# A change to a kernel

A Trainium2 kernel in raw Bass. Each change is traced through the code before it is run; then its result is given, and at the end why.

## The inputs

From the reference program:

~~~python
kernel_name = 'mk_lm_tower_d1_tok_ids2048_r4_6b1248'
_drawn_inputs = setup_inputs
def setup_inputs(seed: int=0):
    np.random.seed(seed)
    _w = jnp.asarray
    def _rec_inputs():
        import jax
        import jax.numpy as jnp
        _rk = jax.random.key(seed)
        x = jax.random.randint(jax.random.fold_in(_rk, 1), (4, 1024), 0, 168, jnp.int32)
        return x
    x = _rec_inputs()
    def _L0_tok_setup():
        import jax, jax.numpy as jnp
        import numpy as np
        NUM_SLOTS = 168
        NUM_CATS = 512
        BATCH, SEQ = (128, 200)
        key = jax.random.key(seed)
        k1, k2 = jax.random.split(key)
        inputs_hour = jax.random.randint(k1, (BATCH, SEQ), 0, NUM_SLOTS)
        catid_time_matrix = jax.random.normal(k2, (NUM_SLOTS, NUM_CATS), dtype=jnp.float32)
        return {'inputs_hour': inputs_hour, 'catid_time_matrix': catid_time_matrix}
    _L0_tok_all = _L0_tok_setup()
    _L0_tok_in = {k: v for k, v in _L0_tok_all.items() if k in ('catid_time_matrix',)}
    del _L0_tok_all
    def _L0_attn_setup():
        import jax, jax.numpy as jnp
        import numpy as np
        import math
        NUM_HEADS = 16
        key = jax.random.key(seed)
        ks = jax.random.split(key, 5)
        B, S, D = (2, 512, 512)
        scale = 1.0 / math.sqrt(D)
        return {'x': jax.random.normal(ks[0], (B, S, D), dtype=jnp.float32), 'Wq': jax.random.normal(ks[1], (D, D), dtype=jnp.float32) * scale, 'Wk': jax.random.normal(ks[2], (D, D), dtype=jnp.float32) * scale, 'Wv': jax.random.normal(ks[3], (D, D), dtype=jnp.float32) * scale, 'Wp': jax.random.normal(ks[4], (D, D), dtype=jnp.float32) * scale}
    _L0_attn_all = _L0_attn_setup()
    _L0_attn_in = {k: v for k, v in _L0_attn_all.items() if k in ('Wq', 'Wk', 'Wv', 'Wp')}
    del _L0_attn_all
    def _L0_ffn_setup():
        import jax, jax.numpy as jnp
        import numpy as np
        B, S, D_IN, D_OUT = (4, 512, 512, 512)
        EPS = 1e-10
        key = jax.random.key(seed)
        kx, kw, kb = jax.random.split(key, 3)
        x = jax.random.normal(kx, (B, S, D_IN), dtype=jnp.float32)
        weight = jax.random.normal(kw, (D_OUT, D_IN), dtype=jnp.float32) * 0.02
        bias = jax.random.normal(kb, (D_OUT,), dtype=jnp.float32) * 0.02
        return {'x': x, 'weight': weight, 'bias': bias}
    _L0_ffn_all = _L0_ffn_setup()
    _L0_ffn_in = {k: v for k, v in _L0_ffn_all.items() if k in ('weight', 'bias')}
    del _L0_ffn_all
    return {'x': x, 'L0_tok_catid_time_matrix': _L0_tok_in['catid_time_matrix'], 'L0_attn_Wq': _L0_attn_in['Wq'], 'L0_attn_Wk': _L0_attn_in['Wk'], 'L0_attn_Wv': _L0_attn_in['Wv'], 'L0_attn_Wp': _L0_attn_in['Wp'], 'L0_ffn_weight': _L0_ffn_in['weight'], 'L0_ffn_bias': _L0_ffn_in['bias']}
def setup_inputs(seed=0):
    import zlib
    import numpy as np
    out = dict(_drawn_inputs(seed))
    spreads = {}
    factors = {}
    for name, (base, spread) in spreads.items():
        noise = np.random.default_rng([zlib.crc32(name.encode()), seed]).standard_normal(out[name].shape)
        drawn = base * np.exp(spread * noise) if base else spread * noise
        out[name] = jnp.asarray(drawn.astype(out[name].dtype))
    for name, factor in factors.items():
        out[name] = (out[name] * factor).astype(out[name].dtype)
    return out
~~~

## The kernel

This version passes the check below. Parts that the changes do not touch are left out, as marked.

~~~python
from contextlib import ExitStack
import concourse.bass as bass
from concourse import mybir
ALU = mybir.AluOpType
ACT = mybir.ActivationFunctionType
AX = mybir.AxisListType
F32 = mybir.dt.float32
F16 = mybir.dt.float16
BF16 = mybir.dt.bfloat16
I32 = mybir.dt.int32
U32 = mybir.dt.uint32
ABSMAX = bass.bass_isa.ReduceOp.absmax
RADD = bass.bass_isa.ReduceOp.add
P = 128
LN_EPS = 1e-5
QUANT_EPS = 1e-10
NEG = -1e30
EXPONENT = 0x7F800000
X_SCALE = 1024.0
def lm_tower_kernel(nc, ids, table, wq_t, wk_t, wv_t, wp_t, wf_t, bias, out, probs_dram):
    B, S = ids.shape
    T, D = table.shape
    H = 16
    HD = D // H
    TB = T - P
    NT = B * S // P
    TPB = S // P
    PAIRS = NT // 2
    KC = D // P
    HG = 3
    NG = -(-H // HG)
    SLOTS = 2 * NG
    UH = 4
    GU = H // UH
# ... lines 35 to 37 left out
    LW, LT, LA = 1, 3, 4
    O_AT = (LA + NG - 1, LA + NG + 1)
    OT_AT = O_AT[1] + 1
    OL_AT = OT_AT + 1
    H_AT = {OL_AT + 1: range(0, 6), OL_AT + 2: range(6, 12)}
    N_AT = OL_AT + 3
    ST_AT = N_AT + 1
    XN_AT = ST_AT + 1
    XT_AT = XN_AT + 1
    XL_AT = XT_AT + 1
    Y_AT = {XL_AT + 1: range(0, 2), XL_AT + 2: range(2, 8)}
    B_AT = XL_AT + 1
    OUT_AT = XL_AT + 3
    BY_DVE = (5,)
    WP_AT, WF_AT = (0, 6), (0, 8)
    MASK_AT = ((1, 0), (1, 2), (2, 0))
    COUNTS_AHEAD = 12
    G_AT = (7, 10, 11, 11)
    PEELED = 3
    INV_SQRT = float(HD) ** -0.5
    ctx = ExitStack()
    with ctx:
        def sb(name, shape, dt):
            return ctx.enter_context(nc.sbuf_tensor(name, shape, dt))
        def sem(name):
            return ctx.enter_context(nc.semaphore(name))
        def pb(name):
            return ctx.enter_context(nc.psum_tensor(name, [P, 512], F32))
        tbl = sb("tbl", [P, 2, D], F32)
        wq = sb("wq", [P, KC, D], F32)
        wk = sb("wk", [P, KC, D], F32)
        wv = sb("wv", [P, KC, D], F32)
        wp = sb("wp", [P, KC, D], F32)
# ... lines 71 to 91 left out
        amax = sb("amax", [P, 4, 2], F32)
# ... lines 93 to 97 left out
        up = sb("up", [P, 4], F32)
# ... lines 99 to 103 left out
        khi = sb("khi", [P, KC, T], F16)
        klo = sb("klo", [P, KC, T], F16)
        kstack = sb("kstack", [P, H, T], F16)
        v_a = sb("v_a", [P, H, V1], F32)
        v_b = sb("v_b", [TB, H, V1], F32)
        v_rest = sb("v_rest", [HG * TB, NG, HG * V1], F32)
        wp_s = wq
        packed = ids_row[:].bitcast(F16).rearrange("p (w c n) -> p w c n", w=4, c=KC)
        wp_hi, wp_lo, wneg, wtern = (packed[:, i] for i in range(4))
        wabs = sb("wabs", [P, 1], F32)
        wsum = sb("wsum", [P, 1], F32)
        thr = sb("thr", [P, 4], F32)
        oh_row = sb("oh_row", [P, 2, B * S], F16)
# ... lines 117 to 121 left out
        NW, NWT = 3, 3
# ... lines 123 to 126 left out
        W = sb("W", [P, NW, HG, T], F32)
        WC = sb("WC", [P, NW, HG * T], F32)
        WT = sb("WT", [P, NWT, 4, P], F32)
# ... lines 130 to 133 left out
        o_hi, o_lo, x_hi, x_lo = (parts[:, i] for i in range(4))
# ... lines 135 to 144 left out
        sc = [pb("sc0"), pb("sc1")]
        ring = [pb("ring0"), pb("ring1")]
        av = [pb("av0"), pb("av1")]
        tl = [pb("tl0"), pb("tl1")]
        s_tbl, s_ids_row, s_ids_col, s_bias = sem("tbl_in"), sem("ids_row_in"), sem("ids_col_in"), sem("bias_in")
        s_wq, s_wk, s_wv, s_wp, s_wf = (sem(f"w{n}_in") for n in "qkvpf")
        s_const, s_zero, s_nmax, s_exp0, s_rsum = (sem(n) for n in ("const_set", "zero_set", "nmax_set", "exp0_done", "rsum_set"))
        s_probs, s_pdram, s_st0, s_var0, s_rstd0, s_lnt = (sem(n) for n in ("probs_set", "probs_stored", "st0_set", "var0_set", "rstd0_set", "lnt_set"))
        s_lntt_ps, s_lntt, s_q_ps, s_k_ps, s_v_ps = (sem(n) for n in ("lntT_psum", "lntT_set", "q_psum", "k_psum", "v_psum"))
        s_amax, s_gmax, s_kmax, s_up, s_downs, s_down = (sem(n) for n in ("amax_set", "gmax_set", "kmax_set", "up_set", "downs_set", "down_set"))
        s_qs, s_qhi, s_qlo = (sem(n) for n in ("qs_set", "qhi_set", "qlo_set"))
        s_ks, s_khi, s_klo, s_kst = (sem(n) for n in ("ks_set", "khi_set", "klo_set", "kstack_in"))
        s_va, s_vb, s_vrest = (sem(n) for n in ("va_set", "vb_set", "vrest_in"))
        s_wps, s_wphi, s_wplo = (sem(n) for n in ("wps_set", "wphi_set", "wplo_set"))
        s_wabs, s_wsum, s_thr, s_wneg, s_wtern = (sem(n) for n in ("wabs_set", "wsum_set", "thr_set", "wneg_set", "wtern_set"))
        s_ohrow, s_ohcol, s_ohsum, s_cnt_ps, s_cnt, s_mask = (sem(n) for n in ("ohrow_set", "ohcol_set", "ohsum_set", "count_psum", "count_set", "mask_set"))
        s_ring_in, s_ring_out = sem("ring_filled"), sem("ring_evacuated")
        s_score, s_nb, s_e = (sem(n) for n in ("scores_ready", "shift_ready", "exp_ready"))
        s_wpool, s_wdve = sem("weighted_by_pool"), sem("weighted_by_dve")
        s_q4 = [sem(f"q4_in{u}") for u in range(GU)]
        s_av, s_now, s_mnow = sem("attended"), sem("count_now_set"), sem("mask_now_set")
        s_rden, s_o, s_ot, s_ohi, s_olo = (sem(n) for n in ("rden_set", "o_ready", "oT_psum", "ohi_ready", "olo_ready"))
        s_h, s_h2, s_st, s_mv, s_vs, s_rstd, s_h2b = (sem(n) for n in ("h_psum", "h2_ready", "stats_ready", "meanvar_ready", "varscaled", "rstd_ready", "h2b_ready"))
        s_xn, s_xt, s_xhi, s_xlo, s_y, s_out = (sem(n) for n in ("xn_ready", "xT_psum", "xhi_ready", "xlo_ready", "y_psum", "out_ready"))
# ... lines 169 to 171 left out
        ids_flat = ids.rearrange("b s -> (b s)")
        def known(p):
            return p.__class__ is int
        def group_behind(p, j, lag):
            back = (j - lag) // SLOTS
            q, jj = p + back, (j - lag) % SLOTS
            if known(p) and not 0 <= q < PAIRS:
                return None
            return q, jj
        def tile_behind(p, j, at):
            if (j - at) % NG:
                return None
            d = (j - at) // NG
            q, s = p + d // 2, d % 2
            if known(p) and not 0 <= q < PAIRS:
                return None
            return q, s
        def gkey(p, j, more=0):
            return p * SLOTS + (j + more)
        def nkey(p, s, more=0):
            return p * 2 + (s + more)
        def wait(eng, s, value):
            if not known(value) or value > 0:
                eng.wait_ge(s, value)
        assert all(G_AT[u] > NG + (UH * u + UH - 1) // HG - 1 for u in range(GU))
        def units_after(j):
            return [u for u in range(GU) if G_AT[u] == j]
        def by_dve(jj):
            return jj % NG in BY_DVE
        DVE_SLOTS = [jj for jj in range(SLOTS) if by_dve(jj)]
        POOL_SLOTS = [jj for jj in range(SLOTS) if not by_dve(jj)]
        def wait_weighted(eng, q, jj):
            if by_dve(jj):
                eng.wait_ge(s_wdve, (q * len(DVE_SLOTS) + (DVE_SLOTS.index(jj) + 1)) * 2)
            else:
                eng.wait_ge(s_wpool, (q * len(POOL_SLOTS) + (POOL_SLOTS.index(jj) + 1)) * 2)
# ... lines 208 to 211 left out
        PER_PAIR = len(uses)
        def ring_index(p, kind, i):
            if known(p) and p < 0:
                return i
            at = uses.index((kind, i))
            if known(p) and p >= PAIRS - 1:
                lost = (GU if p == PAIRS else 0) + sum(k == "g" for k, _ in uses[:at]) * (p == PAIRS - 1)
                return GU - LT + PER_PAIR * p + at - lost
            return p * PER_PAIR + (GU - LT + at)
        def ring_bank(kind, i):
            return (GU - LT + uses.index((kind, i))) % 2
        def ring_of_group(p, j):
            return ring_index(p + (j + LT) // SLOTS, "t", (j + LT) % SLOTS)
        assert PER_PAIR % 2 == 0
        def bank_at(p, kind, i):
            if known(p):
                return ring[ring_index(p, kind, i) % 2]
            return ring[ring_bank(kind, i)]
        def weight(eng, ops, q, jj, c, done):
            n = len(heads[jj % NG])
            eng.wait_ge(s_e, gkey(q, jj, 1))
            if not known(q) or gkey(q, jj) >= NW:
                eng.wait_ge(s_ring_in, ring_of_group(q + (jj - NW) // SLOTS, (jj - NW) % SLOTS) + 1)
            w = W[:, jj % NW, 0:n, :]
            wide = WC[:, jj % NW, 0:n * P].rearrange("p (a t) -> p a t", a=n)
            rest = WC[:, jj % NW, n * P:n * T].rearrange("p (a t) -> p a t", a=n)
            ops.tensor_tensor(wide, w[:, :, 0:P], c[:, :, 0:P].to_broadcast([P, n, P]), ALU.mult).then_inc(done, 1)
            ops.tensor_tensor(rest, w[:, :, P:T], c[:, :, P:T].to_broadcast([P, n, TB]), ALU.mult).then_inc(done, 1)
        block = ctx.enter_context(nc.Block())
        @block.sync
        def _(sp):
            sp.dma_start(tbl[:, 0, :], table[0:P, :]).then_inc(s_tbl, 16)
            sp.dma_start(tbl[0:TB, 1, :], table[P:T, :]).then_inc(s_tbl, 16)
            sp.dma_start(ids_col[:], ids_flat.rearrange("(n p) -> p n", p=P), allow_slow_non_contiguous=True).then_inc(s_ids_col, 16)
            sp.dma_start(wk[:], wk_t.rearrange("(c p) n -> p c n", p=P)).then_inc(s_wk, 16)
            sp.dma_start(ids_row[:], ids_flat.rearrange("(a n) -> a n", a=1).to_broadcast([P, B * S])).then_inc(s_ids_row, 16)
            sp.dma_start(wq[:], wq_t.rearrange("(c p) n -> p c n", p=P)).then_inc(s_wq, 16)
            sp.dma_start(wv[:], wv_t.rearrange("(c p) n -> p c n", p=P)).then_inc(s_wv, 16)
            sp.wait_ge(s_probs, 2)
            sp.dma_start(probs_rows[0:P, :], probs[:, 0, :]).then_inc(s_pdram, 16)
            sp.dma_start(probs_rows[P:T, :], probs[0:TB, 1, :]).then_inc(s_pdram, 16)
            sp.dma_start(wp[:], wp_t.rearrange("(c p) n -> p c n", p=P)).then_inc(s_wp, 16)
            sp.dma_start(wf[:], wf_t.rearrange("(c p) n -> p c n", p=P)).then_inc(s_wf, 16)
            sp.dma_start(bias_b[:], bias.rearrange("(a d) -> a d", a=1).to_broadcast([P, D])).then_inc(s_bias, 16)
            sp.wait_ge(s_khi, 1)
            for r in (0, 1):
                for a in range(4):
                    sp.dma_start(kstack[HD * r:HD * r + HD, a::4, :], khi[HD * a:HD * a + HD, :, :]).then_inc(s_kst, 16)
            sp.wait_ge(s_klo, 1)
            for r in (2, 3):
                for a in range(4):
                    sp.dma_start(kstack[HD * r:HD * r + HD, a::4, :], klo[HD * a:HD * a + HD, :, :]).then_inc(s_kst, 16)
            sp.wait_ge(s_vb, 2)
            sp.wait_ge(s_zero, 2)
            for a in range(HG):
                n = len(range(a, H, HG))
                sp.dma_start(v_rest[TB * a:TB * a + TB, 0:n, V1 * a:V1 * a + V1], v_b[:, a::HG, :]).then_inc(s_vrest, 16)
            def spread(p, u):
                for odd in range(2):
                    for half in range(2):
                        sp.dma_start(q4[64 * half:64 * half + 64, UH * u + odd:UH * u + UH:2, :],
                                     qx[64 * odd:64 * odd + 64, u, :, :]).then_inc(s_q4[u], 16)
            for u in range(GU):
                sp.wait_ge(s_ring_out, u + 1)
                spread(0, u)
            def body(p):
                for j in range(SLOTS):
                    if not known(p) or p < PAIRS - 1:
                        for u in units_after(j):
                            sp.wait_ge(s_ring_out, ring_index(p, "g", u) + 1)
                            spread(p, u)
                    if (t := tile_behind(p, j, OUT_AT)) is not None:
                        q, s = t
                        sp.wait_ge(s_out, nkey(q, s, 1))
                        sp.dma_start(out_rows[bass.ds(q * (2 * P) + s * P, P), :], y[:, s, :]).then_inc(s_store[s], 16)
            for p in range(PEELED):
                body(p)
            with sp.Fori(PEELED, PAIRS - 1) as p:
                body(p)
            body(PAIRS - 1)
            body(PAIRS)
            body(PAIRS + 1)
            for s in range(2):
                sp.wait_ge(s_store[s], 16 * PAIRS)
        @block.gpsimd
        def _(pool):
# ... lines 298 to 302 left out
            nc.gpsimd.memset(ident16[:], 0.0).then_inc(s_const, 1)
            nc.gpsimd.memset(tri[:], 1.0).then_inc(s_const, 1)
            nc.gpsimd.memset(neg_half[:], -0.5).then_inc(s_const, 1)
            pool.wait_ge(s_const, 6)
            nc.gpsimd.affine_select(out=ident[:], in_=ident[:], compare_op=ALU.not_equal, fill=1.0, base=0,
                                    pattern=[[-1, P]], channel_multiplier=1).then_inc(s_const, 1)
            nc.gpsimd.affine_select(out=ident16[:], in_=ident16[:], compare_op=ALU.not_equal, fill=1.0, base=0,
                                    pattern=[[-1, P]], channel_multiplier=1).then_inc(s_const, 1)
            nc.gpsimd.affine_select(out=tri[:], in_=tri[:], compare_op=ALU.is_ge, fill=0.0, base=0,
                                    pattern=[[1, P]], channel_multiplier=-1).then_inc(s_const, 1)
            nc.gpsimd.memset(ones16[:], 1.0).then_inc(s_const, 1)
            nc.gpsimd.memset(amax[:], 0.0).then_inc(s_zero, 1)
            nc.gpsimd.memset(v_rest[:], 0.0).then_inc(s_zero, 1)
            nc.gpsimd.memset(qstack[:, 1], 0.0).then_inc(s_zero, 1)
            pool.wait_ge(s_var0, 2)
            nc.gpsimd.tensor_tensor(rstd0[:, 0:1], var0[:, 0:1], neg_half[:, 0:1], ALU.pow).then_inc(s_rstd0, 1)
            nc.gpsimd.tensor_tensor(rstd0[0:TB, 1:2], var0[0:TB, 1:2], neg_half[0:TB, 0:1], ALU.pow).then_inc(s_rstd0, 1)
            pool.wait_ge(s_ids_col, 16)
            def fetch_ids(q, s):
                nc.gpsimd.tensor_copy(prow_id[:, s:s + 1], ids_col[:, bass.ds(q * 2 + s, 1)]).then_inc(s_pid, 1)
            def fetch(s):
                nc.gpsimd.indirect_dma_start(
                    prow[:, s, :], None, probs_rows[:, :],
                    bass.IndirectOffsetOnAxis(prow_id[:, s:s + 1].bitcast(U32), 0)).then_inc(s_prow[s], 16)
            for s in range(2):
                fetch_ids(0, s)
            pool.wait_ge(s_pdram, 32)
            pool.wait_ge(s_pid, 2)
            for s in range(2):
                fetch(s)
            for i, (w0, w1) in enumerate(((0, 2), (2, 4))):
                pool.wait_ge(s_amax, (4, 7)[i])
                nc.gpsimd.partition_all_reduce(gmax[:, w0:w1, :].rearrange("p a b -> p (a b)"),
                                               amax[:, w0:w1, :].rearrange("p a b -> p (a b)"), P, ABSMAX).then_inc(s_gmax, 1)
            pool.wait_ge(s_wabs, 1)
            nc.gpsimd.partition_all_reduce(wsum[:], wabs[:], P, RADD).then_inc(s_wsum, 1)
            pool.wait_ge(s_cnt, NT)
            pool.wait_ge(s_bias, 16)
            def body(p):
                for j in range(SLOTS):
                    if (t := group_behind(p, j, LW)) is not None and not by_dve(j - LW):
                        q, jj = t
                        if jj % NG == 0:
                            pool.wait_ge(s_now, nkey(q, jj // NG, 1))
                        weight(pool, nc.gpsimd, q, jj, count_now[:, jj // NG:jj // NG + 1, :], s_wpool)
                    if (t := tile_behind(p, j, ST_AT)) is not None:
                        q, s = t
                        pool.wait_ge(s_vs, nkey(q, s, 1))
                        wait(pool, s_xn, nkey(q, s, -1))
                        nc.gpsimd.tensor_tensor(rstd[:, s:s + 1], vs[:, s:s + 1], neg_half[:, 0:1],
                                                ALU.pow).then_inc(s_rstd, 1)
                    if (t := tile_behind(p, j, B_AT)) is not None:
                        q, s = t
                        more = not known(q) or q < PAIRS - 1
                        pool.wait_ge(s_h2, nkey(q, s, 1))
                        if more:
                            fetch_ids(q + 1, s)
                        wait(pool, s_out, nkey(q, s, -1))
                        if more:
                            pool.wait_ge(s_pid, nkey(q, s, 3))
                        nc.gpsimd.tensor_tensor(h2b[:, s, :], h2[:, s, :], bias_b[:], ALU.add).then_inc(s_h2b, 1)
                        if more:
                            fetch(s)
# ... lines 366 to 373 left out
        def _(act):
            for c, n in ((0, P), (1, TB)):
                act.wait_ge(s_nmax, c + 1)
                nc.scalar.activation(probs[0:n, c, :], tbl[0:n, c, :], ACT.Exp, bias=nmax[0:n, c:c + 1],
                                     accum_out=esum[0:n, c:c + 1]).then_inc(s_exp0, 1)
            for half in range(2):
                act.wait_ge(s_lntt_ps, half + 1)
                nc.scalar.copy(lnt_t[:, 2 * half:2 * half + 2, :],
                               tl[half][:, 0:2 * T].rearrange("p (c t) -> p c t", t=T)).then_inc(s_lntt, 1)
            def evacuate_counts(e):
                act.wait_ge(s_cnt_ps, e + 1)
                for b in range(2):
                    nc.scalar.copy(count[:, (2 * (e % 2) + b) * TPB + e // 2, :],
                                   tl[e % 2][:, b * T:b * T + T]).then_inc(s_cnt, 1)
            for e in range(COUNTS_AHEAD):
                evacuate_counts(e)
            act.wait_ge(s_zero, 3)
            for kc, n in ((0, P), (1, TB)):
                act.wait_ge(s_qs, kc + 1)
                src = qs[0:n, kc, :].rearrange("p (h d) -> p h d", h=H)
                nc.scalar.copy(qstack[0:n, kc, :, 0, :], src).then_inc(s_qhi, 1)
            act.wait_ge(s_ks, 2)
            nc.scalar.copy(khi[:], ks[:]).then_inc(s_khi, 1)
            for e in range(COUNTS_AHEAD, 2 * TPB):
                evacuate_counts(e)
            def evacuate_gather(u, bank):
                nc.scalar.copy(qx[:, u, :, :], bank[:].rearrange("p (v i) -> p v i", v=2)).then_inc(s_ring_out, 1)
            for u in range(GU):
                act.wait_ge(s_ring_in, u + 1)
                evacuate_gather(u, ring[u % 2])
            act.wait_ge(s_wf, 16)
            nc.scalar.activation(ids_row[:, 0:KC * D].bitcast(F32), wf[:].rearrange("p c n -> p (c n)"), ACT.Abs,
                                 accum_out=wabs[:]).then_inc(s_wabs, 1)
            def body(p):
                for j in range(SLOTS):
                    if (t := group_behind(p, j, LT)) is not None:
                        q, jj = t
                        act.wait_ge(s_ring_in, ring_index(p, "t", j) + 1)
                        wait(act, s_av, gkey(q, jj, 1 - NWT))
                        used = (HG + 1 if len(heads[jj % NG]) == HG else 2) * P
                        nc.scalar.copy(WT[:, jj % NWT, 0:used // P, :], bank_at(p, "t", j)[:, 0:used].rearrange(
                            "p (a i) -> p a i", i=P)).then_inc(s_ring_out, 1)
                    if not known(p) or p < PAIRS - 1:
                        for u in units_after(j):
                            act.wait_ge(s_ring_in, ring_index(p, "g", u) + 1)
                            act.wait_ge(s_q4[u], p * 64 + 64)
                            evacuate_gather(u, bank_at(p, "g", u))
                    if group_behind(p, j, 0) is not None:
                        n = len(heads[j % NG])
                        act.wait_ge(s_nb, gkey(p, j, 1))
                        if not known(p) or gkey(p, j) >= NW:
                            wait_weighted(act, p + (j - NW) // SLOTS, (j - NW) % SLOTS)
                        for a in range(n):
                            ex = nc.scalar.activation(W[:, j % NW, a, :], sc[j % 2][:, a * T:a * T + T], ACT.Exp,
                                                      bias=nb[:, j % 4, a:a + 1], scale=-1.0)
                        ex.then_inc(s_e, 1)
                    if known(p) and (p, j) == WP_AT:
                        act.wait_ge(s_wps, 1)
                        nc.scalar.copy(wp_hi, wp_s[:]).then_inc(s_wphi, 1)
                    if (t := tile_behind(p, j, OT_AT)) is not None:
                        q, s = t
                        act.wait_ge(s_ot, nkey(q, s, 1))
                        wait(act, s_h, nkey(q, s, -1))
                        nc.scalar.copy(o_hi[:, s], tl[s][:].rearrange("p (c i) -> p c i", c=KC)).then_inc(s_ohi, 1)
                    if (t := tile_behind(p, j, XT_AT)) is not None:
                        q, s = t
                        act.wait_ge(s_xt, nkey(q, s, 1))
                        wait(act, s_y, nkey(q, s, -1))
                        nc.scalar.copy(x_hi[:, s], tl[s][:].rearrange("p (c i) -> p c i", c=KC)).then_inc(s_xhi, 1)
            for p in range(PEELED):
                body(p)
            with act.Fori(PEELED, PAIRS - 1) as p:
                body(p)
            body(PAIRS - 1)
            body(PAIRS)
            body(PAIRS + 1)
        @block.vector
        def _(dve):
            dve.wait_ge(s_tbl, 32)
            for c, n in ((0, P), (1, TB)):
                nc.vector.tensor_reduce(nmax[0:n, c:c + 1], tbl[0:n, c, :], AX.X, ALU.max,
                                        negate=True).then_inc(s_nmax, 1)
            for c, n in ((0, P), (1, TB)):
                dve.wait_ge(s_exp0, c + 1)
                nc.vector.reciprocal(rsum[0:n, c:c + 1], esum[0:n, c:c + 1]).then_inc(s_rsum, 1)
                dve.wait_ge(s_rsum, c + 1)
                nc.vector.tensor_scalar(probs[0:n, c, :], probs[0:n, c, :], rsum[0:n, c:c + 1], None,
                                        ALU.mult).then_inc(s_probs, 1)
            for c, n in ((0, P), (1, TB)):
                dve.wait_ge(s_probs, c + 1)
# ... lines 464 to 470 left out
            def one_hot(b):
                nc.vector.tensor_tensor(
                    oh_col[:, b], ids_col[:, b * TPB:(b + 1) * TPB].unsqueeze(2).to_broadcast([P, TPB, T]),
                    id_free[:].unsqueeze(1).to_broadcast([P, TPB, T]), ALU.is_equal).then_inc(s_ohcol, 1)
            one_hot(0)
            for c, n in ((0, P), (1, TB)):
                dve.wait_ge(s_rstd0, c + 1)
                nc.vector.tensor_scalar(lnt[0:n, c, :], probs[0:n, c, :], mv0[0:n, c, 0:1], rstd0[0:n, c:c + 1],
                                        ALU.subtract, ALU.mult).then_inc(s_lnt, 1)
            for b in range(1, B):
                one_hot(b)
# ... lines 482 to 488 left out
            for c in range(2):
                nc.vector.tensor_scalar(oh_row[:, c, :], ids_row[:], id_part[:, c:c + 1], None,
                                        ALU.is_equal).then_inc(s_ohrow, 1)
            dve.wait_ge(s_zero, 1)
            for c in range(2):
                dve.wait_ge(s_k_ps, c + 1)
                nc.vector.tensor_reduce(amax[:, 1, c:c + 1], av[c][:, 0:2 * T], AX.X, ALU.max,
                                        apply_absolute_value=True).then_inc(s_amax, 1)
            for c, n in ((0, P), (1, TB)):
                dve.wait_ge(s_q_ps, c + 1)
                nc.vector.tensor_reduce(amax[0:n, 0, c:c + 1], sc[c][0:n, :], AX.X, ALU.max,
                                        apply_absolute_value=True).then_inc(s_amax, 1)
            def scale_up(i, w0, w1):
                dve.wait_ge(s_gmax, i + 1)
                nc.vector.tensor_reduce(kmax[:, w0:w1], gmax[:, w0:w1, :], AX.X, ALU.max).then_inc(s_kmax, 1)
                dve.wait_ge(s_kmax, 4 * i + 1)
                nc.vector.tensor_scalar(kmag[:, w0:w1], kmax[:, w0:w1], 1e-18, None, ALU.max).then_inc(s_kmax, 1)
                dve.wait_ge(s_kmax, 4 * i + 2)
                nc.vector.tensor_scalar(power[:, w0:w1].bitcast(U32), kmag[:, w0:w1].bitcast(U32), EXPONENT, None,
                                        ALU.bitwise_and).then_inc(s_kmax, 1)
                nc.vector.tensor_scalar(upinv[:, w0:w1].bitcast(U32), kmag[:, w0:w1].bitcast(U32), EXPONENT, EXPONENT,
                                        ALU.bitwise_and, ALU.bitwise_xor).then_inc(s_kmax, 1)
                dve.wait_ge(s_kmax, 4 * i + 4)
                nc.vector.tensor_scalar(up[:, w0:w1], upinv[:, w0:w1], 4096.0, None, ALU.mult).then_inc(s_up, 1)
            scale_up(0, 0, 2)
            nc.vector.tensor_tensor(downs[:, 0:1], power[:, 0:1], power[:, 1:2], ALU.mult).then_inc(s_downs, 1)
            dve.wait_ge(s_downs, 1)
            nc.vector.tensor_scalar(down[:, 0:1], downs[:, 0:1], -2.0 ** -26, INV_SQRT, ALU.mult, ALU.mult).then_inc(s_down, 1)
            dve.wait_ge(s_up, 1)
            for kc, n in ((0, P), (1, TB)):
                nc.vector.tensor_scalar(qs[0:n, kc, :], sc[kc][0:n, :], up[0:n, 0:1], None, ALU.mult).then_inc(s_qs, 1)
            for c in range(2):
                nc.vector.tensor_scalar(ks[:, 2 * c:2 * c + 2, :].rearrange("p c t -> p (c t)"), av[c][:, 0:2 * T],
                                        up[:, 1:2], None, ALU.mult).then_inc(s_ks, 1)
            for kc, n in ((0, P), (1, TB)):
                dve.wait_ge(s_qs, kc + 1)
                dve.wait_ge(s_qhi, kc + 1)
                nc.vector.tensor_tensor(qstack[0:n, kc, :, 1, :], qs[0:n, kc, :].rearrange("p (h d) -> p h d", h=H),
                                        qstack[0:n, kc, :, 0, :], ALU.subtract).then_inc(s_qlo, 1)
            dve.wait_ge(s_khi, 1)
            dve.wait_ge(s_ks, 2)
            nc.vector.tensor_tensor(klo[:], ks[:], khi[:], ALU.subtract).then_inc(s_klo, 1)
            dve.wait_ge(s_wp, 16)
            nc.vector.tensor_reduce(amax[:, 3, 0:1], wp[:].rearrange("p c n -> p (c n)"), AX.X, ALU.max,
                                    apply_absolute_value=True).then_inc(s_amax, 1)
            for c, n in ((0, P), (1, TB)):
                dve.wait_ge(s_v_ps, c + 1)
                nc.vector.tensor_reduce(amax[0:n, 2, c:c + 1], ring[c][0:n, :], AX.X, ALU.max,
                                        apply_absolute_value=True).then_inc(s_amax, 1)
            scale_up(1, 2, 4)
            dve.wait_ge(s_up, 2)
            nc.vector.tensor_scalar(v_b[:, :, 0:HD], ring[1][0:TB, :].rearrange("p (h d) -> p h d", h=H), up[0:TB, 2:3],
                                    None, ALU.mult).then_inc(s_vb, 1)
            nc.vector.memset(v_b[:, :, HD:V1], 1.0).then_inc(s_vb, 1)
            nc.vector.tensor_scalar(v_a[:, :, 0:HD], ring[0][:].rearrange("p (h d) -> p h d", h=H), up[:, 2:3],
                                    None, ALU.mult).then_inc(s_va, 1)
            nc.vector.memset(v_a[:, :, HD:V1], 1.0).then_inc(s_va, 1)
            dve.wait_ge(s_cnt, NT)
            def make_mask(b):
                h = slice(b * TPB, (b + 1) * TPB)
                nc.vector.tensor_scalar(mask[:, h, :], count[:, h, :], 0.0, NEG, ALU.is_equal, ALU.mult).then_inc(s_mask, 1)
            make_mask(0)
            def prepare_wp():
                nc.vector.tensor_tensor(downs[:, 1:2], power[:, 2:3], power[:, 3:4], ALU.mult).then_inc(s_downs, 1)
                dve.wait_ge(s_downs, 2)
                nc.vector.tensor_scalar(down[:, 1:2], downs[:, 1:2], 2.0 ** -26, None, ALU.mult).then_inc(s_down, 1)
                nc.vector.tensor_scalar(wp_s[:], wp[:], up[:, 3:4], None, ALU.mult).then_inc(s_wps, 1)
                dve.wait_ge(s_wphi, 1)
                dve.wait_ge(s_wps, 1)
                nc.vector.tensor_tensor(wp_lo, wp_s[:], wp_hi, ALU.subtract).then_inc(s_wplo, 1)
            def prepare_wf():
                dve.wait_ge(s_wsum, 1)
                nc.vector.tensor_scalar(thr[:, 0:1], wsum[:], 1.0 / (D * D), None, ALU.mult).then_inc(s_thr, 1)
                dve.wait_ge(s_thr, 1)
                nc.vector.tensor_scalar(thr[:, 1:2], thr[:, 0:1], QUANT_EPS, 0.5, ALU.add, ALU.mult).then_inc(s_thr, 1)
                nc.vector.tensor_scalar(thr[:, 3:4], thr[:, 0:1], 1.0 / X_SCALE, None, ALU.mult).then_inc(s_thr, 1)
                dve.wait_ge(s_thr, 3)
                nc.vector.tensor_scalar(thr[:, 2:3], thr[:, 1:2], -1.0, None, ALU.mult).then_inc(s_thr, 1)
                dve.wait_ge(s_thr, 4)
                nc.vector.tensor_scalar(wneg, wf[:], thr[:, 2:3], None, ALU.is_lt).then_inc(s_wneg, 1)
                dve.wait_ge(s_wneg, 1)
                nc.vector.scalar_tensor_tensor(out=wtern.rearrange("p c n -> p (c n)"),
                                               in0=wf[:].rearrange("p c n -> p (c n)"), scalar=thr[:, 1:2],
                                               in1=wneg.rearrange("p c n -> p (c n)"), op0=ALU.is_gt,
                                               op1=ALU.subtract).then_inc(s_wtern, 1)
            dve.wait_ge(s_down, 1)
            scores_out = dve.alloc_register("scores_out")
            def copy_mask(q, s):
                nc.vector.tensor_copy(mask_now[:, s % 2:s % 2 + 1, :],
                                      mask[:, bass.ds(q * 2 + s, 1), :]).then_inc(s_mnow, 1)
# ... lines 579 to 682 left out
        def _(pe):
# ... lines 684 to 693 left out
            def counts(n):
                for _ in range(n):
# ... lines 696 to 701 left out
                    if e == 0:
                        pe.wait_ge(s_lntt, 2)
                    wait(pe, s_cnt, 2 * (e - 1))
                    bank = tl[e % 2][:, 0:2 * T].rearrange("p (b t) -> p b t", b=2)
                    mm = nc.tensor.matmul(bank, tri[:], oh_col[:, 2 * b2:2 * b2 + 2, c, :], start=True, stop=(c == 0))
# ... lines 707 to 714 left out
                    mm = nc.tensor.matmul(av[g // 2][:, (g % 2) * T:(g % 2) * T + T], wk[:, c, g * P:g * P + P],
                                          lnt_t[:, c, :], start=(c == 0), stop=(c == KC - 1), skip_group_check=True)
                if g % 2:
                    mm.then_inc(s_k_ps, 1)
            for w, loaded, banks, made in ((wq, s_wq, sc, s_q_ps), (wv, s_wv, ring, s_v_ps)):
                pe.wait_ge(loaded, 16)
                for kc, (t0, n) in enumerate(((0, P), (P, TB))):
                    for c in range(KC):
                        mm = nc.tensor.matmul(banks[kc][0:n, :], lnt_t[:, c, t0:t0 + n], w[:, c, :],
                                              start=(c == 0), stop=(c == KC - 1))
                        if c == KC - 1:
                            mm.then_inc(made, 1)
                        counts(1)
            def gather(pair, u, bank):
                for v in range(UH // 2):
                    for kc in range(2):
                        rhs = oh_row[:, kc, bass.ds(pair * (2 * P), 2 * P)]
                        mm = nc.tensor.matmul(bank[:, v * 2 * P:(v + 1) * 2 * P],
                                              qstack[:, kc, UH * u + 2 * v:UH * u + 2 * v + 2, :, :].rearrange(
                                                  "p h r d -> p (h r d)"), rhs, start=(kc == 0), stop=(kc == 1))
                mm.then_inc(s_ring_in, 1)
            pe.wait_ge(s_ohrow, 2)
            pe.wait_ge(s_qlo, 2)
            pe.wait_ge(s_qhi, 2)
            pe.wait_ge(s_zero, 3)
            pe.wait_ge(s_va, 2)
            for u in range(GU):
                wait(pe, s_ring_out, u - 1)
                gather(0, u, ring[u % 2])
            pe.wait_ge(s_ks, 2)
            pe.wait_ge(s_kst, 16 * 16)
            pe.wait_ge(s_vrest, 16 * HG)
            def scores(p, j):
                s, g = j // NG, j % NG
                n = len(heads[g])
                for u in sorted({heads[g][0] // UH, heads[g][-1] // UH}):
                    pe.wait_ge(s_q4[u], p * 64 + 64)
                wait(pe, s_e, gkey(p, j, -1))
                for a, h in enumerate(heads[g]):
                    mm = nc.tensor.matmul(sc[j % 2][:, a * T:a * T + T], q4[:, h, s * P:s * P + P], kstack[:, h, :],
                                          start=True, stop=True, skip_group_check=True)
                mm.then_inc(s_score, 1)
            def transposes(p, j):
                q, jj = group_behind(p, j, LT)
                n = len(heads[jj % NG])
                e = ring_index(p, "t", j)
                pe.wait_ge(s_ring_out, e - 1)
                wait_weighted(pe, q, jj)
                bank, w = bank_at(p, "t", j), WC[:, jj % NW, :]
                for a in range(n):
                    nc.tensor.transpose(bank[:, a * P:a * P + P], w[:, a * P:a * P + P], ident[:])
                nc.tensor.transpose(bank[0:n * TB, n * P:n * P + P], w[:, n * P:n * T], ident[:]).then_inc(s_ring_in, 1)
            def attend(q, jj):
                s, g = jj // NG, jj % NG
                n = len(heads[g])
                pe.wait_ge(s_ring_out, ring_of_group(q, jj) + 1)
                b = 0 if heads[g][0] < HB0 else 1
                if heads[g][0] in (0, HB0):
                    wait(pe, s_o, nkey(q, s) * 2 + (b - 1))
                first = heads[g][0] in (0, HB0)
                for a, h in enumerate(heads[g]):
                    at = V1 * (h - HB0 * b)
                    nc.tensor.matmul(av[b][:, at:at + V1], WT[:, jj % NWT, a, :], v_a[:, h, :],
                                     start=(first and a == 0), stop=False, skip_group_check=True)
                at = V1 * (heads[g][0] - HB0 * b)
                nc.tensor.matmul(av[b][:, at:at + n * V1], WT[0:n * TB, jj % NWT, n, :], v_rest[0:n * TB, g, 0:n * V1],
                                 start=False, stop=(g in (NG // 2 - 1, NG - 1)), skip_group_check=True).then_inc(s_av, 1)
            def turn(src, s):
                for c in range(KC):
                    mm = nc.tensor.transpose(tl[s][:, c * P:c * P + P], src[:, s, c * P:c * P + P], ident[:])
                return mm
            wp_passes = [(c, a, b) for c in range(KC) for a, b in ((o_hi, wp_hi), (o_hi, wp_lo), (o_lo, wp_hi))]
            wf_passes = [(c, a, wtern) for a in (x_hi, x_lo) for c in range(KC)]
            def project(s, passes, which):
                for i in which:
                    c, a, b = passes[i]
                    mm = nc.tensor.matmul(tl[s][:], a[:, s, c, :], b[:, c, :], start=(i == 0), stop=(i == len(passes) - 1))
                return mm
            def body(p):
                for j in range(SLOTS):
                    if group_behind(p, j, 0) is not None:
                        scores(p, j)
                    if group_behind(p, j, LT) is not None:
                        transposes(p, j)
                    if (t := group_behind(p, j, LA)) is not None:
                        attend(*t)
                    if not known(p) or p < PAIRS - 1:
                        for u in units_after(j):
                            pe.wait_ge(s_ring_out, ring_index(p, "g", u) - 1)
                            gather(p + 1, u, bank_at(p, "g", u))
                    if (t := tile_behind(p, j, OT_AT)) is not None:
                        q, s = t
                        pe.wait_ge(s_o, nkey(q, s) * 2 + 2)
                        wait(pe, s_out, nkey(q, s, -1))
                        turn(o32, s).then_inc(s_ot, 1)
                    for at, which in H_AT.items():
                        if (t := tile_behind(p, j, at)) is not None:
                            q, s = t
                            if which[0] == 0:
                                pe.wait_ge(s_olo, nkey(q, s, 1))
                                if known(q) and q == 0:
                                    pe.wait_ge(s_wplo, 1)
                            mm = project(s, wp_passes, which)
                            if which[-1] == len(wp_passes) - 1:
                                mm.then_inc(s_h, 1)
                    if (t := tile_behind(p, j, XT_AT)) is not None:
                        q, s = t
                        pe.wait_ge(s_xn, nkey(q, s, 1))
                        turn(xn, s).then_inc(s_xt, 1)
                    for at, which in Y_AT.items():
                        if (t := tile_behind(p, j, at)) is not None:
                            q, s = t
                            if which[0] == 0:
                                pe.wait_ge(s_xlo, nkey(q, s, 1))
                                if known(q) and q == 0:
                                    pe.wait_ge(s_wtern, 1)
                            mm = project(s, wf_passes, which)
                            if which[-1] == len(wf_passes) - 1:
                                mm.then_inc(s_y, 1)
# ... lines 834 to 840 left out
def kernel(x, L0_tok_catid_time_matrix, L0_attn_Wq, L0_attn_Wk, L0_attn_Wv, L0_attn_Wp, L0_ffn_weight, L0_ffn_bias):
# ... lines 842 to 855 left out
    args = [nc.dram_tensor(n, a.shape, mybir.dt.from_np(a.dtype), kind="ExternalInput").ap() for n, a in arrays.items()]
    shape = (*arrays["ids"].shape, arrays["table"].shape[1])
    out = nc.dram_tensor("out", shape, F32, kind="ExternalOutput").ap()
    scratch = nc.dram_tensor("probs_by_id", arrays["table"].shape, F32, kind="Internal").ap()
# ... lines 860 to 863 left out
~~~

## The check

Each version is built for the chip and then run in the instruction-level simulator with its race detector on. The run must end, and the outputs must be finite and agree with the reference within bounds. A version can fail by a data race, a semaphore race, a deadlock, NaN or inf, wrong values, a read of memory that it has not written, or a refusal by the build. The simulator fills memory that was never written with NaN and refuses most reads of bytes that still belong to an earlier tile.

## Change 1, to the kernel above

~~~diff
--- before.py
+++ after.py
@@ -51,6 +51,7 @@
     BY_DVE = (5,)
     WP_AT, WF_AT = (0, 6), (0, 8)
     MASK_AT = ((1, 0), (1, 2), (2, 0))
+    KLO_BY_POOL = [(2, 2), (2, 3), (3, 0), (3, 1), (3, 2), (3, 3)]
     COUNTS_AHEAD = 12
     G_AT = (7, 10, 11, 11)
     PEELED = 3
@@ -107,7 +108,6 @@
         v_a = sb("v_a", [P, H, V1], F32)
         v_b = sb("v_b", [TB, H, V1], F32)
         v_rest = sb("v_rest", [HG * TB, NG, HG * V1], F32)
-        wp_s = wq
         packed = ids_row[:].bitcast(F16).rearrange("p (w c n) -> p w c n", w=4, c=KC)
         wp_hi, wp_lo, wneg, wtern = (packed[:, i] for i in range(4))
         wabs = sb("wabs", [P, 1], F32)
@@ -153,12 +153,12 @@
         s_lntt_ps, s_lntt, s_q_ps, s_k_ps, s_v_ps = (sem(n) for n in ("lntT_psum", "lntT_set", "q_psum", "k_psum", "v_psum"))
         s_amax, s_gmax, s_kmax, s_up, s_downs, s_down = (sem(n) for n in ("amax_set", "gmax_set", "kmax_set", "up_set", "downs_set", "down_set"))
         s_qs, s_qhi, s_qlo = (sem(n) for n in ("qs_set", "qhi_set", "qlo_set"))
-        s_ks, s_khi, s_klo, s_kst = (sem(n) for n in ("ks_set", "khi_set", "klo_set", "kstack_in"))
+        s_ks, s_khi, s_klo, s_kst, s_kst_pool = (sem(n) for n in ("ks_set", "khi_set", "klo_set", "kstack_in", "kstack_in_by_pool"))
         s_va, s_vb, s_vrest = (sem(n) for n in ("va_set", "vb_set", "vrest_in"))
-        s_wps, s_wphi, s_wplo = (sem(n) for n in ("wps_set", "wphi_set", "wplo_set"))
+        s_wphi, s_wplo = (sem(n) for n in ("wphi_set", "wplo_set"))
         s_wabs, s_wsum, s_thr, s_wneg, s_wtern = (sem(n) for n in ("wabs_set", "wsum_set", "thr_set", "wneg_set", "wtern_set"))
         s_ohrow, s_ohcol, s_ohsum, s_cnt_ps, s_cnt, s_mask = (sem(n) for n in ("ohrow_set", "ohcol_set", "ohsum_set", "count_psum", "count_set", "mask_set"))
-        s_ring_in, s_ring_out = sem("ring_filled"), sem("ring_evacuated")
+        s_ring_zero, s_ring_in, s_ring_out = sem("ring_zero"), sem("ring_filled"), sem("ring_evacuated")
         s_score, s_nb, s_e = (sem(n) for n in ("scores_ready", "shift_ready", "exp_ready"))
         s_wpool, s_wdve = sem("weighted_by_pool"), sem("weighted_by_dve")
         s_q4 = [sem(f"q4_in{u}") for u in range(GU)]
@@ -260,7 +260,8 @@
             sp.wait_ge(s_klo, 1)
             for r in (2, 3):
                 for a in range(4):
-                    sp.dma_start(kstack[HD * r:HD * r + HD, a::4, :], klo[HD * a:HD * a + HD, :, :]).then_inc(s_kst, 16)
+                    if (r, a) not in KLO_BY_POOL:
+                        sp.dma_start(kstack[HD * r:HD * r + HD, a::4, :], klo[HD * a:HD * a + HD, :, :]).then_inc(s_kst, 16)
             sp.wait_ge(s_vb, 2)
             sp.wait_ge(s_zero, 2)
             for a in range(HG):
@@ -330,10 +331,17 @@
             pool.wait_ge(s_pid, 2)
             for s in range(2):
                 fetch(s)
-            for i, (w0, w1) in enumerate(((0, 2), (2, 4))):
-                pool.wait_ge(s_amax, (4, 7)[i])
+            def reduce_amax(w0, w1):
                 nc.gpsimd.partition_all_reduce(gmax[:, w0:w1, :].rearrange("p a b -> p (a b)"),
                                                amax[:, w0:w1, :].rearrange("p a b -> p (a b)"), P, ABSMAX).then_inc(s_gmax, 1)
+            pool.wait_ge(s_amax, 5)
+            reduce_amax(0, 2)
+            pool.wait_ge(s_klo, 1)
+            for i, (r, a) in enumerate(KLO_BY_POOL):
+                if i == len(KLO_BY_POOL) // 2:
+                    pool.wait_ge(s_amax, 7)
+                    reduce_amax(2, 4)
+                nc.gpsimd.dma_start(kstack[HD * r:HD * r + HD, a::4, :], klo[HD * a:HD * a + HD, :, :]).then_inc(s_kst_pool, 16)
             pool.wait_ge(s_wabs, 1)
             nc.gpsimd.partition_all_reduce(wsum[:], wabs[:], P, RADD).then_inc(s_wsum, 1)
             pool.wait_ge(s_cnt, NT)
@@ -400,10 +408,14 @@
                 nc.scalar.copy(qx[:, u, :, :], bank[:].rearrange("p (v i) -> p v i", v=2)).then_inc(s_ring_out, 1)
             for u in range(GU):
                 act.wait_ge(s_ring_in, u + 1)
-                evacuate_gather(u, ring[u % 2])
+                evacuate_gather(u, sc[u % 2])
             act.wait_ge(s_wf, 16)
+            act.wait_ge(s_ohrow, 2)
             nc.scalar.activation(ids_row[:, 0:KC * D].bitcast(F32), wf[:].rearrange("p c n -> p (c n)"), ACT.Abs,
                                  accum_out=wabs[:]).then_inc(s_wabs, 1)
+            act.wait_ge(s_up, 2)
+            act.wait_ge(s_wabs, 1)
+            nc.scalar.activation(wp_hi, wp[:], ACT.Copy, scale=up[:, 3:4]).then_inc(s_wphi, 1)
             def body(p):
                 for j in range(SLOTS):
                     if (t := group_behind(p, j, LT)) is not None:
@@ -427,9 +439,6 @@
                             ex = nc.scalar.activation(W[:, j % NW, a, :], sc[j % 2][:, a * T:a * T + T], ACT.Exp,
                                                       bias=nb[:, j % 4, a:a + 1], scale=-1.0)
                         ex.then_inc(s_e, 1)
-                    if known(p) and (p, j) == WP_AT:
-                        act.wait_ge(s_wps, 1)
-                        nc.scalar.copy(wp_hi, wp_s[:]).then_inc(s_wphi, 1)
                     if (t := tile_behind(p, j, OT_AT)) is not None:
                         q, s = t
                         act.wait_ge(s_ot, nkey(q, s, 1))
@@ -449,6 +458,7 @@
             body(PAIRS + 1)
         @block.vector
         def _(dve):
+            nc.vector.memset(ring[1][:], 0.0).then_inc(s_ring_zero, 1)
             dve.wait_ge(s_tbl, 32)
             for c, n in ((0, P), (1, TB)):
                 nc.vector.tensor_reduce(nmax[0:n, c:c + 1], tbl[0:n, c, :], AX.X, ALU.max,
@@ -494,6 +504,9 @@
                 dve.wait_ge(s_k_ps, c + 1)
                 nc.vector.tensor_reduce(amax[:, 1, c:c + 1], av[c][:, 0:2 * T], AX.X, ALU.max,
                                         apply_absolute_value=True).then_inc(s_amax, 1)
+            dve.wait_ge(s_wp, 16)
+            nc.vector.tensor_reduce(amax[:, 3, 0:1], wp[:].rearrange("p c n -> p (c n)"), AX.X, ALU.max,
+                                    apply_absolute_value=True).then_inc(s_amax, 1)
             for c, n in ((0, P), (1, TB)):
                 dve.wait_ge(s_q_ps, c + 1)
                 nc.vector.tensor_reduce(amax[0:n, 0, c:c + 1], sc[c][0:n, :], AX.X, ALU.max,
@@ -528,9 +541,6 @@
             dve.wait_ge(s_khi, 1)
             dve.wait_ge(s_ks, 2)
             nc.vector.tensor_tensor(klo[:], ks[:], khi[:], ALU.subtract).then_inc(s_klo, 1)
-            dve.wait_ge(s_wp, 16)
-            nc.vector.tensor_reduce(amax[:, 3, 0:1], wp[:].rearrange("p c n -> p (c n)"), AX.X, ALU.max,
-                                    apply_absolute_value=True).then_inc(s_amax, 1)
             for c, n in ((0, P), (1, TB)):
                 dve.wait_ge(s_v_ps, c + 1)
                 nc.vector.tensor_reduce(amax[0:n, 2, c:c + 1], ring[c][0:n, :], AX.X, ALU.max,
@@ -552,10 +562,11 @@
                 nc.vector.tensor_tensor(downs[:, 1:2], power[:, 2:3], power[:, 3:4], ALU.mult).then_inc(s_downs, 1)
                 dve.wait_ge(s_downs, 2)
                 nc.vector.tensor_scalar(down[:, 1:2], downs[:, 1:2], 2.0 ** -26, None, ALU.mult).then_inc(s_down, 1)
-                nc.vector.tensor_scalar(wp_s[:], wp[:], up[:, 3:4], None, ALU.mult).then_inc(s_wps, 1)
                 dve.wait_ge(s_wphi, 1)
-                dve.wait_ge(s_wps, 1)
-                nc.vector.tensor_tensor(wp_lo, wp_s[:], wp_hi, ALU.subtract).then_inc(s_wplo, 1)
+                nc.vector.scalar_tensor_tensor(out=wp_lo.rearrange("p c n -> p (c n)"),
+                                               in0=wp[:].rearrange("p c n -> p (c n)"), scalar=up[:, 3:4],
+                                               in1=wp_hi.rearrange("p c n -> p (c n)"), op0=ALU.mult,
+                                               op1=ALU.subtract).then_inc(s_wplo, 1)
             def prepare_wf():
                 dve.wait_ge(s_wsum, 1)
                 nc.vector.tensor_scalar(thr[:, 0:1], wsum[:], 1.0 / (D * D), None, ALU.mult).then_inc(s_thr, 1)
@@ -718,6 +729,7 @@
                     mm.then_inc(s_k_ps, 1)
             for w, loaded, banks, made in ((wq, s_wq, sc, s_q_ps), (wv, s_wv, ring, s_v_ps)):
                 pe.wait_ge(loaded, 16)
+                pe.wait_ge(s_ring_zero, 1)
                 for kc, (t0, n) in enumerate(((0, P), (P, TB))):
                     for c in range(KC):
                         mm = nc.tensor.matmul(banks[kc][0:n, :], lnt_t[:, c, t0:t0 + n], w[:, c, :],
@@ -737,13 +749,13 @@
             pe.wait_ge(s_qlo, 2)
             pe.wait_ge(s_qhi, 2)
             pe.wait_ge(s_zero, 3)
-            pe.wait_ge(s_va, 2)
             for u in range(GU):
                 wait(pe, s_ring_out, u - 1)
-                gather(0, u, ring[u % 2])
+                gather(0, u, sc[u % 2])
+            pe.wait_ge(s_ring_out, GU)
             pe.wait_ge(s_ks, 2)
-            pe.wait_ge(s_kst, 16 * 16)
-            pe.wait_ge(s_vrest, 16 * HG)
+            pe.wait_ge(s_kst, 16 * (16 - len(KLO_BY_POOL)))
+            pe.wait_ge(s_kst_pool, 16 * len(KLO_BY_POOL))
             def scores(p, j):
                 s, g = j // NG, j % NG
                 n = len(heads[g])
@@ -759,6 +771,8 @@
                 n = len(heads[jj % NG])
                 e = ring_index(p, "t", j)
                 pe.wait_ge(s_ring_out, e - 1)
+                if known(p) and gkey(q, jj) == 0:
+                    pe.wait_ge(s_va, 2)
                 wait_weighted(pe, q, jj)
                 bank, w = bank_at(p, "t", j), WC[:, jj % NW, :]
                 for a in range(n):
@@ -769,6 +783,9 @@
                 n = len(heads[g])
                 pe.wait_ge(s_ring_out, ring_of_group(q, jj) + 1)
                 b = 0 if heads[g][0] < HB0 else 1
+                if known(q) and gkey(q, jj) == 0:
+                    pe.wait_ge(s_va, 2)
+                    pe.wait_ge(s_vrest, 16 * HG)
                 if heads[g][0] in (0, HB0):
                     wait(pe, s_o, nkey(q, s) * 2 + (b - 1))
                 first = heads[g][0] in (0, HB0)
~~~

### Trace

1. Hunks in order.
 - `KLO_BY_POOL` names six (r, a) pairs.
 - `wp_s = wq` goes.
 - `s_wps` goes; `s_kst_pool` and `s_ring_zero` come.
 - SP skips six `klo` DMAs.
 - Pool: `s_amax` threshold 4 becomes 5, `reduce_amax` is called twice, with six `kstack` DMAs around the second call.
 - ACT: first gathers are evacuated from `sc`; waits on `s_ohrow`, `s_up`, `s_wabs`; `wp_hi` is made before the body, and the `WP_AT` copy goes.
 - DVE: memset of `ring[1]`; the `wp` amax moves before the q amax; `wp_lo` becomes one fused instruction.
 - PE: `s_ring_zero` wait, gathers into `sc`, split `kst` waits, `s_va` and `s_vrest` waits moved to first use.

2. Counts for `kstack`. SP issues 8 `khi` DMAs plus (2,0) and (2,1), so 10 DMAs and 160 on `s_kst`; PE waits `16 * (16 - 6)` = 160. Pool issues 6, giving 96 on `s_kst_pool`; PE waits 96. Both waits are for the full total, so a partial completion cannot meet them. The union of pairs covers rows r = 2, 3 and all a once each. Source and destination are both F16, [32, 4, 168], so no cast. Pool waits `s_klo` 1 before reading `klo`.

3. `s_amax` order. DVE issues k (2), `wp` (1), q (2), then v (2): values 2, 3, 5, 7. All come from one engine, whose queue the Trainium skill's PSUM page gives as strict FIFO. At 5 the four columns of `amax[:, 0:2]` are set; at 7, `amax[:, 2:4]`, with `amax[:, 3, 1]` from the zero memset. While Pool reads bytes 0 to 15, v writes bytes 16 to 23, so there is no overlap. The moved `wp` reduce still follows `dve.wait_ge(s_zero, 1)`.

4. Could the new Pool order close a cycle? The first reduce needs q, k and `wp`; SP issues `wp` after `s_probs` only. Then `s_klo` needs `s_khi` (ACT) and `up` of the first scale, both behind the first reduce. The wait for 7 needs `s_v_ps`. PE's v loop needs `wv`, `s_ring_zero` and the `counts` waits; beyond the first 12, ACT evacuates counts after `s_qs` and `s_ks`, which hang on the first reduce alone. `counts` is partly left out but not altered. Pool's `s_wabs` wait comes after the second reduce, and ACT's new `s_up` 2 wait comes after it has issued the Abs; the second scale needs Pool's second reduce, which does not need `s_wabs`. Acyclic.

5. Gathers in `sc`. What still reads `sc` when gather 0 writes? DVE reads q for amax and `qs`; PE waits `s_qlo` 2, which DVE posts after those reads, with a `s_qs` wait between. For u = 2, `wait(pe, s_ring_out, 1)` means `sc[0]` was evacuated; u = 3 waits 2 for `sc[1]`. Each gather writes columns 0:256 and 256:512, the full bank that ACT copies. The new `pe.wait_ge(s_ring_out, GU)` means all four evacuations finished before `scores(0, 0)` writes `sc[0]` and `scores(0, 1)` writes `sc[1]`. Without it, those two have no effective `s_e` wait (values -1 and 0); with it, a bank conflict with ACT is excluded.

6. First use of `ring` after v. PE no longer waits `s_va` before the gathers, so who protects v in the ring banks? DVE reads `ring[1]` for `v_b`, then `ring[0]` for `v_a`. The next writer is `transposes(0, 3)`: q = 0, jj = 0, `gkey` = 0, `p` known, so it waits `s_va` 2, after both reads in DVE's queue. `transposes(0, 4)` follows on PE. Ring gathers in the body start at j = 7. The first transpose waits only for earlier `s_ring_out` values, already reached at 4; its ring bank had no pending evacuation, since those were of `sc`. The `uses` list is left out, but its indices are unchanged.

7. Rows never written. With three heads, the rest transpose writes `bank[0:120, 384:512]`, while ACT copies all 128 partitions. Formerly the full-bank gathers filled rows 120 to 127. Now `ring[0]` received v on all 128 rows and 512 columns. `ring[1]` received v only on rows 0:40, so rows 120:128 rest on the new memset. That is F32 over the whole bank, legal for VectorE, and PE waits `s_ring_zero` 1 before its matmuls into that bank. The v matmul clears written bits, not data, over its quadrants; transposes overwrite. So every copied row is defined. The unseen opening of PE's queue (lines 684 to 693) could in principle touch `ring`; the visible lines put that phase's results in `tl`.

8. Attention operands. `attend(0, 0)` runs at p = 0, j = 4 and waits `s_va` 2 and `s_vrest` 48, which is HG = 3 DMAs. Only `attend` reads `v_a` and `v_rest`, and PE's later attends follow it in order. `s_vrest` needs `s_vb` 2, which DVE posts without waiting on PE's body. The `av` banks still have the `s_ks` 2 wait earlier.

9. `ids_row` aliasing. The row is 16,384 bytes: `wp_hi` 0 to 4095, `wp_lo` 4096 to 8191, then `wneg`, `wtern`. Abs overwrites bytes 0 to 8191; DVE's `oh_row` comparisons read all of them. PE's initial gathers already required `s_ohrow`, and ACT now waits 2 itself. `wp_hi` follows `act.wait_ge(s_wabs, 1)`, so the overlap with Abs's output is ordered. `wp_lo` follows `s_wphi`, hence Abs as well.

10. New arithmetic. ACT computes F16 of `wp * up`; DVE computes `wp * up - wp_hi`. `up` is a power of two, so this equals the former split through `wp_s`. ACT waits `s_up` 2 before reading `up[:, 3:4]`; DVE waited for it before `v_b`. All operands start at partition 0 and in SBUF. ScalarE takes scale as a per-partition pointer per the Trainium skill's ScalarE page. Whether the builder takes one with `Copy` is the one operand question not shown here. No printed line still names `wp_s` or `s_wps`, apart from the removed ones; the left-out DVE body calls `prepare_wp`, which no longer needs either.

11. Can DVE's `s_wphi` wait stall? ACT posts it before its body, needing `s_wf`, `s_up` 2 and the four evacuations; none depends on the DVE body. SP issues the spreads after `s_vb`, also earlier than that body. Semaphores grow by one net.

12. Weighing: the riskiest new access is PE's reuse of `sc` for the first gathers, closed by `pe.wait_ge(s_ring_out, GU)`; next is the undefined part of `ring[1]`, closed by the memset. The pointer scale with `Copy` and the unseen lines leave a small doubt. The forecast is a pass.

Verdict before the run: it passes the check (chance of passing: 88 in 100).

### Result

The version passed the check.

## Why change 1 passed

A near version read memory that it had not written, or went out of bounds:

~~~text
RuntimeError: Attempt to read data for psum tensor ring1 (id: 4) accessed memory that's partially uninitialized
~~~

From that version to this one:

~~~diff
--- before.py
+++ after.py
@@ -159,5 +159,5 @@
         s_wabs, s_wsum, s_thr, s_wneg, s_wtern = (sem(n) for n in ("wabs_set", "wsum_set", "thr_set", "wneg_set", "wtern_set"))
         s_ohrow, s_ohcol, s_ohsum, s_cnt_ps, s_cnt, s_mask = (sem(n) for n in ("ohrow_set", "ohcol_set", "ohsum_set", "count_psum", "count_set", "mask_set"))
-        s_ring_in, s_ring_out = sem("ring_filled"), sem("ring_evacuated")
+        s_ring_zero, s_ring_in, s_ring_out = sem("ring_zero"), sem("ring_filled"), sem("ring_evacuated")
         s_score, s_nb, s_e = (sem(n) for n in ("scores_ready", "shift_ready", "exp_ready"))
         s_wpool, s_wdve = sem("weighted_by_pool"), sem("weighted_by_dve")
@@ -440,4 +440,14 @@
                                                       bias=nb[:, j % 4, a:a + 1], scale=-1.0)
                         ex.then_inc(s_e, 1)
+                    if (t := tile_behind(p, j, OT_AT)) is not None:
+                        q, s = t
+                        act.wait_ge(s_ot, nkey(q, s, 1))
+                        wait(act, s_h, nkey(q, s, -1))
+                        nc.scalar.copy(o_hi[:, s], tl[s][:].rearrange("p (c i) -> p c i", c=KC)).then_inc(s_ohi, 1)
+                    if (t := tile_behind(p, j, XT_AT)) is not None:
+                        q, s = t
+                        act.wait_ge(s_xt, nkey(q, s, 1))
+                        wait(act, s_y, nkey(q, s, -1))
+                        nc.scalar.copy(x_hi[:, s], tl[s][:].rearrange("p (c i) -> p c i", c=KC)).then_inc(s_xhi, 1)
             for p in range(PEELED):
                 body(p)
@@ -449,4 +459,5 @@
         @block.vector
         def _(dve):
+            nc.vector.memset(ring[1][:], 0.0).then_inc(s_ring_zero, 1)
             dve.wait_ge(s_tbl, 32)
             for c, n in ((0, P), (1, TB)):
@@ -719,4 +730,5 @@
             for w, loaded, banks, made in ((wq, s_wq, sc, s_q_ps), (wv, s_wv, ring, s_v_ps)):
                 pe.wait_ge(loaded, 16)
+                pe.wait_ge(s_ring_zero, 1)
                 for kc, (t0, n) in enumerate(((0, P), (P, TB))):
                     for c in range(KC):
~~~

The easiest place to break was `ring[1]`, a ring bank filled by rest transposes. Each three-head group ends with `bank[0:n * TB, n * P:n * P + P]`, which is rows 0:120 of columns 384:512, yet ACT copies `bank_at(p, "t", j)[:, 0:used]` over all 128 rows. Rows 120:128 need an earlier writer.

In the earlier passing kernel the first gathers went to `ring[u % 2]` and filled both banks. This change moves them to `sc[u % 2]`. `ring[0]` still gets v on all 128 rows, but `ring[1]` gets v only on rows 0:40 (`banks[kc][0:n, :]` with n = TB). `nc.vector.memset(ring[1][:], 0.0)` supplies the rest, and `pe.wait_ge(s_ring_zero, 1)` keeps it ahead of PE's v matmuls.

The near version lacks the memset, its semaphore and the wait. It also lacks ACT's `o_hi` and `x_hi` copies in the body; those read `tl`, so their absence cannot make a fault in `ring1`. Its message names `ring1` as "partially uninitialized" on a read. The message gives no instruction; likely it is ACT's copy of the first group transposed into that bank. The rule that decides it, no read of memory never written, comes from the stated check and the message.

Of the block that holds the rest, `attend` uses only `WT[0:n * TB, jj % NWT, n, :]`, so those eight rows reach no result; wrong values on a chip without the memset are not expected, and no such run is shown.

The trace in hindsight. The forecast was right. Step 7 decided it: 3 × 40 = 120 rows written, 128 copied, v on rows 0:40 of `ring[1]`, the rest held by the memset. Recounting 160 and 96 for `kstack`, 5 and 7 for `s_amax`, and 48 for `s_vrest` agrees with the code. 

Step 12 put the reuse of `sc` first; the near run shows the `ring[1]` memset as the line without which a run failed.

The pass settles for the build the doubt about `Copy` with a pointer scale. Steps resting on left-out lines: 4 and 6 in part (`counts`, `uses`), 7 for PE's opening, and 10, which takes it that the DVE body calls `prepare_wp`.

To carry over. When a change moves writes out of a PSUM bank, check whether a later full-partition copy of that bank relied on them for rows that its own producers leave unwritten.
